# A change to a kernel

A Trainium2 kernel in raw Bass. Each change is traced through the code before it is run; then its result is given, and at the end why.

## The inputs

The reference program's inputs, by name, type and shape:

~~~text
x: float32 [8, 128, 512]
itok_B_3_7: int32 [8]
itok_Bx16_0_63: int32 [8, 16]
itok_B_207_1644: int32 [8]
L0_cond_A: float32 [8, 512, 16]
L0_cond_B: float32 [8, 16, 512]
L0_attn_weight_qkv: float32 [6144, 512]
L0_attn_weight_proj: float32 [512, 4096]
L0_cond2_Wq: float32 [4096, 512]
L0_cond2_Wk: float32 [1024, 512]
L0_cond2_Wv: float32 [1024, 512]
L0_cond2_Wo: float32 [512, 4096]
L0_cond2_q_norm_w: float32 [128]
L0_cond2_k_norm_w: float32 [128]
L0_cond2_k_cache: float32 [64, 32, 8, 128]
L0_cond2_v_cache: float32 [64, 32, 8, 128]
L0_ffn_W_base: float32 [512, 512]
L0_ffn_b_base: float32 [512]
L0_ffn_W_gate: float32 [8, 512]
L0_ffn_A: float32 [8, 16, 512]
L0_ffn_B: float32 [8, 512, 16]
~~~

## The kernel

This version passes the check below. Parts that the changes do not touch are left out, as marked.

~~~python
from contextlib import ExitStack
import numpy as np
import concourse.bass as bass
from concourse import mybir
F32 = mybir.dt.float32
F32R = mybir.dt.float32r
BF16 = mybir.dt.bfloat16
I32 = mybir.dt.int32
U32 = mybir.dt.uint32
ALU = mybir.AluOpType
ACT = mybir.ActivationFunctionType
AX = mybir.AxisListType
P = 128
N = 8
HID = 512
NC_ = HID // P
R = 16
G = 8
HG = 4
NH = G * HG
PAGE = 32
CACHED = 512
KC = CACHED // P
KEYS = CACHED + P
E = 8
# ... lines 26 to 29 left out
QW = HG * P
PW = QW + 2 * P
TILES_W = 10
# ... lines 33 to 35 left out
def block_program(nc, x, ids_adapter, table_pages, cache_len, lora_a, lora_b, w_qkv, w_proj, wq, wk, wv, wo,
# ... lines 37 to 40 left out
    with ctx:
        def at(name, shape, dt, kb):
            return nc.alloc_sbuf_tensor_at(name, shape, dt, offset=base0 + int(kb * KB))
        def sem(name):
            return ctx.enter_context(nc.semaphore(name))
# ... lines 46 to 48 left out
        xin = at("xin", [P, N, HID], F32, 40)
# ... lines 50 to 78 left out
        wo_hi = at("wo_hi", [P, 2, HG, HID], F32R, 48)
        wo_lo = at("wo_lo", [P, 2, HG, HID], F32R, 64)
# ... lines 81 to 85 left out
        qT_hi = at("qT_hi", [P, QW], F32R, 114)
        qT_lo = at("qT_lo", [P, QW], F32R, 116)
        rope_a = at("rope_a", [P, HG + 1, P], F32, 118)
        rope_b = at("rope_b", [P, HG + 1, P], F32, 120.5)
        kT_hi = at("kT_hi", [P, 2, KEYS], F32R, 123)
        kT_lo = at("kT_lo", [P, 2, KEYS], F32R, 128)
        wa_hi = at("wa_hi", [P, 2, NC_, PW], F32R, 136)
        wa_lo = at("wa_lo", [P, 2, NC_, PW], F32R, 160)
        wtile = at("wtile", [P, 2, HID], F32, 184)
        kraw = at("kraw", [P, 2, KC, P], F32, 188)
        vraw = at("vraw", [P, 2, KC, P], F32, 192)
        tab = at("tab", [P, 2, 4, P], F32, 196)
        mask = at("mask", [P, 2, KEYS], BF16, 200)
# ... lines 99 to 121 stand in the diff
        SM = 206.0
        blockmask = at("blockmask", [P, N], F32, SM)
# ... lines 124 to 143 left out
        ps_a = ctx.enter_context(nc.psum_tensor("ps_a", [P, 2 * HID], F32))
        ps_b = ctx.enter_context(nc.psum_tensor("ps_b", [P, 2 * HID], F32))
        ps_t = [ctx.enter_context(nc.psum_tensor(f"ps_t{i}", [P, HID], F32)) for i in range(2)]
        ps_q = ctx.enter_context(nc.psum_tensor("ps_q", [P, HID], F32))
        ps_o = ctx.enter_context(nc.psum_tensor("ps_o", [P, HID], F32))
# ... lines 149 to 156 left out
        x_in = [sem(f"x_in{i}") for i in range(2)]
# ... lines 158 to 173 left out
        tb = sem("tb")
        sin_ok = sem("sin_ok")
        tab_out = sem("tab_out")
        idx_ok = sem("idx_ok")
# ... lines 178 to 185 left out
        y_full = sem("y_full")
        y_done = sem("y_done")
        y_red = sem("y_red")
        fv_full = sem("fv_full")
# ... lines 190 to 196 left out
        zt_done = sem("zt_done")
        out2_full = sem("out2_full")
        out2_done = sem("out2_done")
        xres_in = [sem(f"xres_in{i}") for i in range(2)]
        x2_out = [sem(f"x2_out{i}") for i in range(2)]
        x2t_full = sem("x2t_full")
        x2t_hi = sem("x2t_hi")
        x2t_lo = sem("x2t_lo")
# ... lines 205 to 208 left out
        init3 = sem("init3")
        t_full = sem("t_full")
        t_hi = sem("t_hi")
        t_lo = sem("t_lo")
        s_full = sem("s_full")
        s_read = sem("s_read")
# ... lines 215 to 219 left out
        akv_full = sem("akv_full")
# ... lines 221 to 237 left out
        vc_lo = sem("vc_lo")
        pv_full = sem("pv_full")
        o_hi = sem("o_hi")
        o_lo = sem("o_lo")
        f_full = sem("f_full")
# ... lines 243 to 250 stand in the diff
        g_full = sem("g_full")
        gm = sem("gm")
# ... lines 253 to 255 left out
        ht_full = sem("ht_full")
# ... lines 257 to 261 left out
        x2b = sem("x2b")
        eb_ok = sem("eb_ok")
# ... lines 264 to 272 stand in the diff
        assert PER_G % 2 == 0
# ... lines 274 to 280 stand in the diff
        PAIRS = [(s, tp) for s in range(N) for tp in range(s // 2 + 1)]
        def y_bank(s, end):
            if end:
                return ps_a[:, (s % 2) * HID:(s % 2 + 1) * HID]
            return ps_o if s % 2 == 0 else ps_q
        def w_dst(wa, wo_t, wpar, t):
            one = bass.ds(wpar, 1)
            if t < 6:
                return wa[:, one, :, t * P:(t + 1) * P].rearrange("p a c m -> p (a c) m")
            return wo_t[:, one, :, (t - 6) * P:(t - 5) * P].rearrange("p a h m -> p (a h) m")
        def hi_lo_target(name, g, kpar1, lo):
# ... lines 292 to 298 left out
            if name[0] == "D":
                h = int(name[1])
                return pT[:, 0:KC, h * P:(h + 1) * P], HID
            return w_dst((wa_hi, wa_lo)[lo], (wo_hi, wo_lo)[lo], (g + 1) % 2, int(name[1:])), HID
        def wait_alone(eng, s, value):
            eng.wait_ge(s, value)
            eng.sem_inc(waits_alone, 1)
        block = ctx.enter_context(nc.Block())
# ... lines 307 to 321 stand in the diff
                sp.dma_start(bsel[R * n:R * n + R, :],
                             lora_b[bass.ds(a_id, 1), :, :].rearrange("a r i -> (a r) i")).then_inc(lora_in, 16)
# ... lines 324 to 341 left out
            def load_tables(n, par):
                sp.dma_start(tab[:, par, :, :].rearrange("p a d -> p (a d)"), tab_d[n]).then_inc(tab_in[par], 16)
                sp.dma_start(mask[:, par, 0:CACHED], mask_d[n]).then_inc(tab_in[par], 16)
            def load_wtile(g, t, slot):
                if t < HG:
                    src = wq[bass.ds(g * QW + t * P, P), :]
                elif t == HG:
                    src = wk[bass.ds(g * P, P), :]
                elif t == HG + 1:
                    src = wv[bass.ds(g * P, P), :]
# ... lines 352 to 359 stand in the diff
                        sp.dma_start(mask_d[n], maskall[:, n, :]).then_inc(tab_out, 16)
                sp.wait_ge(out2_done, s + 1)
                sp.dma_start(x2_d[s], x2sb[:, s % 2, :]).then_inc(x2_out[s % 2], 16)
                if s + 2 < N:
                    sp.dma_start(xres[:, s % 2, :], x[s + 2]).then_inc(xres_in[s % 2], 16)
                if s == 5:
# ... lines 366 to 376 stand in the diff
                if not last and n == 0:
                    wait_alone(sp, t_full, base)
                    load_wtile(g + 1, 0, 0)
                    load_wtile(g + 1, 1, 1)
                for name in groups_of(n, last):
                    if name[0] == "W" and int(name[1:]) + 2 < TILES_W:
                        t = int(name[1:])
                        wait_alone(sp, t_full, base + t_index(n, name, last)[0] + 1)
                        load_wtile(g + 1, t + 2, t % 2)
                if not (last and n >= N - 2):
                    wait_alone(sp, s_read, J * 4 + 4 + 2)
                    load_tables((n + 2) % N, n % 2)
            with sp.Fori(0, G - 1) as g:
                for n in range(N):
# ... lines 391 to 404 stand in the diff
                sp.dma_start(x2r[:, n, :], x2_d[n]).then_inc(x2r_in[n], 16)
            for n in range(N):
                sp.wait_ge(fin_done, n + 1)
                sp.dma_start(out[n], fin[:, n % 2, :]).then_inc(fin_out[n % 2], 16)
                if n + 2 < N:
                    sp.dma_start(x2r[:, n % 2, :], x2_d[n + 2]).then_inc(x2r_in[n % 2], 16)
# ... lines 411 to 413 left out
        def _(pool):
            pool.memset(ident[:], 0.0).then_inc(ident_ok, 1)
# ... lines 416 to 467 left out
            def step(g, n, last):
# ... lines 469 to 474 left out
                idx = idx_a if n < N - 2 else idx_b
# ... lines 476 to 484 left out
                if more:
                    wait_alone(pool, vc_lo, J + 1)
# ... lines 487 to 498 left out
            with pool.Fori(0, G - 1) as g:
                for n in range(N):
# ... lines 501 to 513 stand in the diff
        def mm3(pe, o, l_hi, l_lo, r_hi, r_lo, start, stop):
            pe.matmul(o, l_hi, r_lo, start=start, stop=False)
# ... lines 516 to 518 left out
        def _(pe):
            pe.wait_ge(ident_ok, 2)
            for n in range(N):
                pe.wait_ge(x_in[n // 4], 16)
                if n >= 2:
                    pe.wait_ge(xt_act if n % 2 == 0 else xt_dve, n // 2)
                for c in range(NC_):
                    mm = pe.transpose(ps_t[n % 2][:, c * P:(c + 1) * P], xin[:, n, c * P:(c + 1) * P], ident[:])
                mm.then_inc(xt_full, 1)
            pe.wait_ge(lora_in, 32 * N)
            for c in range(NC_):
                mm = pe.transpose(ps_q[:, c * P:(c + 1) * P], bsel[:, c * P:(c + 1) * P], ident[:])
# ... lines 531 to 534 left out
            for h in range(2):
                for c in range(NC_):
                    mm = pe.matmul(ps_a[:, h * HID:(h + 1) * HID], bselT[:, c, :],
# ... lines 538 to 549 left out
                def transposed(i, srcs):
                    pe.wait_ge(t2_done, t0 + i + 1)
                    for c, src in enumerate(srcs):
                        mm = pe.transpose(ps_t[i % 2][:, c * P:(c + 1) * P], src, ident[:])
                    return mm.then_inc(t2_full, 1)
# ... lines 555 to 615 left out
            def z_transposes(k):
                pe.wait_ge(z_done, k + 1)
                for half in range(2):
                    if k >= 1:
                        pe.wait_ge(zt_done, 2 * (k - 1) + half + 1)
                    for i in range(4):
                        g = 4 * half + i
                        mm = pe.transpose(ps_t[half][:, i * P:(i + 1) * P],
# ... lines 624 to 626 left out
            def z_products(k):
                s, tp = PAIRS[k]
                o = ps_o if s % 2 == 0 else ps_q
                if tp == 0 and s >= 2:
                    pe.wait_ge(out2_done, s - 1)
                for g in range(G):
                    if g % 4 == 0:
                        pe.wait_ge(zt_done, 2 * k + g // 4 + 1)
                    mm = pe.matmul(o[:, :], zT_ring[:, k % 2, g, :], fold_v[:, tp, g, :],
                                   start=(tp == 0 and g == 0), stop=(tp == s // 2 and g == G - 1))
                if tp == s // 2:
                    mm.then_inc(out2_full, 1)
            def x2_transposes(s):
                pe.wait_ge(out2_done, s + 1)
                if s >= 2:
                    pe.wait_ge(x2t_lo, s - 1)
                for c in range(NC_):
# ... lines 644 to 649 stand in the diff
                    z_transposes(k + 1)
                z_products(k)
# ... lines 652 to 658 stand in the diff
                for o, i in outs_ins:
                    mm = pe.transpose(ps_t[bank][:, o * P:(o + 1) * P], i, ident[:])
                return mm.then_inc(t_full, 1)
            def w_tile(idx, bank, t, arrivals):
                pe.wait_ge(wt_in[t % 2], arrivals)
                transposed(idx, bank, [(c, wtile[:, t % 2, c * P:(c + 1) * P]) for c in range(NC_)])
            def k_group(idx, bank, g, n):
                pe.wait_ge(kg_in[n % 2], (g * 4 + n // 2 + 1) * 64)
                transposed(idx, bank, [(c, kraw[:, n % 2, c, :]) for c in range(KC)])
            def project_q(n, wpar, cs):
                for c in cs:
                    wh, wl = (w[:, bass.ds(wpar, 1), c, 0:QW].rearrange("p a m -> p (a m)") for w in (wa_hi, wa_lo))
                    mm = mm3(pe, ps_q[:, :], x2T_hi[:, c, n, :], x2T_lo[:, c, n, :], wh, wl, c == 0, c == NC_ - 1)
                if cs[-1] == NC_ - 1:
                    mm.then_inc(aq_full, 1)
            def project_kv(n, wpar):
                for c in range(NC_):
                    wh, wl = (w[:, bass.ds(wpar, 1), c, QW:PW].rearrange("p a m -> p (a m)") for w in (wa_hi, wa_lo))
# ... lines 677 to 692 stand in the diff
            def values(cs, own_group, last_head_group):
                for c in cs:
                    if c == 0:
                        pe.wait_ge(t_lo, last_head_group + 1 + 2)
                    if c == KC:
                        pe.wait_ge(t_lo, own_group + 1 + 2)
                    mm = mm3(pe, ps_o[:, :], v_hi[:, c, :], v_lo[:, c, :], pT_hi[:, c, :], pT_lo[:, c, :],
                             c == 0, c == KC)
                if cs[-1] == KC:
                    mm.then_inc(pv_full, 1)
            def out_proj(wpar, heads):
                for h in heads:
                    wh, wl = (w[:, bass.ds(wpar, 1), h, :].rearrange("p a m -> p (a m)") for w in (wo_hi, wo_lo))
                    mm = mm3(pe, ps_o[:, :], oT_hi[:, h, :], oT_lo[:, h, :], wh, wl, h == 0, h == HG - 1)
# ... lines 707 to 712 stand in the diff
                par = n % 2
                names = groups_of(n, last)
                first = first and n == 0
                nxt = not (last and n == N - 1)
# ... lines 717 to 720 left out
                def idx(name):
                    i, bank = t_index(n, name, last)
                    return base + i, bank
                def scores(h):
                    pe.wait_ge(s_read, J * 4 + h + 1)
# ... lines 726 to 730 left out
                    mm3(pe, s[:, CACHED:KEYS], qT_hi[:, q], qT_lo[:, q], kT_hi[:, par, CACHED:KEYS],
                        kT_lo[:, par, CACHED:KEYS], True, True).then_inc(s_full, 1)
                def probs_group(h):
                    pe.wait_ge(p_dve if h < 2 else p_act, J * 2 + h % 2 + 1)
                    transposed(*idx(f"D{h}"), [(c, sm[:, h, c * P:(c + 1) * P]) for c in range(KC)])
                pe.wait_ge(t_lo, start + (2 if first else 0))
# ... lines 737 to 745 stand in the diff
                    values(range(KC + 1), start - 1, start - 2)
                if nxt:
                    k_group(*idx("K"), g + (n == N - 1), n1)
                    pe.wait_ge(rq_done, J + 1)
                    pe.wait_ge(sqq_done, (J + 1) * HG + 1)
                    if n == N - 1:
                        pe.wait_ge(t_lo, base + t_index(6, "W9", last)[0] + 1 + 2)
# ... lines 753 to 778 left out
                if nxt:
                    pe.wait_ge(s_read, J * 4 + 4 + 2)
                    own_k(J + 1)
                transposed(*idx("DS"), [(h, sm[:, h, CACHED:KEYS]) for h in range(HG)])
            for n in range(N):
                step(0, n, True, False)
            with pe.Fori(1, G - 1) as g:
                for n in range(N):
                    step(g, n, False, False)
# ... lines 788 to 815 stand in the diff
                    mm = pe.transpose(ps_t[n % 2][:, c * P:(c + 1) * P], y[:, n, c * P:(c + 1) * P], ident[:])
                mm.then_inc(yt_full, 1)
            def base_and_gate(n):
                pe.wait_ge(yt_done, n + 1)
                if n >= 2:
                    pe.wait_ge(fin_done, n - 1)
                    pe.wait_ge(hw_done, n - 1)
                for c in range(NC_):
# ... lines 824 to 831 stand in the diff
                    pe.wait_ge(ht_done, n)
                pe.transpose(ps_q[:, 0:P], hw[:, n % 2, :, :].rearrange("p e r -> p (e r)"), ident[:]
                             ).then_inc(ht_full, 1)
                pe.wait_ge(ht_done, n + 1)
# ... lines 836 to 847 stand in the diff
            for n in range(0, N, 2):
                act.wait_ge(xt_full, n + 1)
                act.activation(xT[:, :, n, :], ps_t[0][:, :].rearrange("p (c b) -> p c b", c=NC_), ACT.Copy
                               ).then_inc(xt_act, 1)
            act.wait_ge(xt_dve, N // 2)
            act.sem_inc(t2_done, 2)
            act.sem_inc(fv_even, 1)
# ... lines 855 to 861 left out
            def part_a(g, old=True):
                def copy_group(i):
                    act.wait_ge(t2_full, g * 10 + i + 1)
                    if i < 6:
                        dst, src = wT[:, i, :, :], ps_t[i % 2][:, :].rearrange("p (c b) -> p c b", c=NC_)
                    else:
                        dst, src = wpT[:, i - 6, :], ps_t[i % 2][:, :]
# ... lines 869 to 882 left out
            def soft_exp(i):
                s0, count = SOFT[i]
# ... lines 885 to 892 left out
            for h in range(HG):
                act.wait_ge(fv_full, (G - 1) * 4 + h + 1)
# ... lines 895 to 897 left out
            def x2_hi(s):
                act.wait_ge(x2t_full, s + 1)
                act.activation(x2T_hi[:, :, s, :],
                               ps_b[:, (s % 2) * HID:(s % 2 + 1) * HID].rearrange("p (c b) -> p c b", c=NC_),
                               ACT.Copy).then_inc(x2t_hi, 1)
            for k in range(len(PAIRS)):
# ... lines 904 to 906 left out
                    soft_exp(2)
# ... lines 908 to 919 stand in the diff
                if len(dst.shape) == 3:
                    src = src.rearrange("p (c m) -> p c m", c=dst.shape[1])
                act.activation(dst, src, ACT.Copy).then_inc(t_hi, 1)
            def copy_kv(J):
                act.wait_ge(akv_full, J + 1)
                act.activation(kvown[:, :, :].rearrange("p a d -> p (a d)"), ps_o[:, 0:2 * P], ACT.Copy
# ... lines 926 to 930 left out
            def own_k_hi(J, par):
                act.wait_ge(kt_full, J + 1)
                act.activation(kT_hi[:, par, CACHED:KEYS], ps_k, ACT.Copy).then_inc(kt_hi, 1)
            def squares_q(J, par, heads=range(HG)):
                for h in heads:
                    if h == 0:
                        act.wait_ge(ro_ab, (J + 1) * 3)
                    act.wait_ge(sqq_done, J * HG + h + 1)
# ... lines 939 to 955 stand in the diff
                base = g * PER_G + PRO
                names = groups_of(n, last)
                nxt = not (last and n == N - 1)
# ... lines 959 to 964 stand in the diff
                    act.wait_ge(s_read, J * 4 + h + 1 + 2)
                    act.activation(sm[:, h, :], sm[:, h, :], ACT.Exp, bias=mn[:, h:h + 1], scale=-1.0,
                                   accum_out=den[:, h:h + 1]).then_inc(e_done, 1)
                def own_v_hi():
                    act.wait_ge(kv_copied, J + 1)
                    act.wait_ge(pv_full, J + 1)
                    act.activation(v_hi[:, KC, :], kvown[:, 1, :], ACT.Copy).then_inc(vs_hi, 1)
# ... lines 972 to 978 stand in the diff
                exponentials(1)
                if len(w) > 1:
                    group(w[1])
                if not first:
                    output_hi(J)
# ... lines 984 to 1007 left out
            with act.Fori(1, G - 1) as g:
                for n in range(N):
# ... lines 1010 to 1035 stand in the diff
                act.wait_ge(gm, n + 1)
                act.activation(routes[:, n % 2, 0, :], ps_b[:, (n % 2) * HID + P:(n % 2) * HID + P + E], ACT.Exp,
                               bias=route1[:, n % 2, 0:1], accum_out=route1[:, n % 2, 1:2]).then_inc(ge, 1)
            def hw_copy(n):
# ... lines 1040 to 1047 stand in the diff
                    hw_copy(n - 1)
            hw_copy(N - 1)
        @block.vector
        def _(dve):
# ... lines 1052 to 1207 left out
            def tables():
                dve.wait_ge(sin_ok, 2)
                for which, w in ((0, qn_b), (2, kn_b)):
                    for half in range(2):
                        wh = w[:, 64 * half:64 * half + 64].unsqueeze(1).broadcast_to([P, N, 64])
                        dve.tensor_tensor(tabs[:, :, which, 64 * half:64 * half + 64], cos_t[:], wh, ALU.mult
                                          ).then_inc(tb, 1)
                    dve.scalar_tensor_tensor(out=tabs[:, :, which + 1, 0:64], in0=sin_t[:], scalar=-1.0,
                                             in1=w[:, 64:128].unsqueeze(1).broadcast_to([P, N, 64]),
                                             op0=ALU.mult, op1=ALU.mult).then_inc(tb, 1)
                    dve.tensor_tensor(tabs[:, :, which + 1, 64:128], sin_t[:],
                                      w[:, 0:64].unsqueeze(1).broadcast_to([P, N, 64]), ALU.mult).then_inc(tb, 1)
                for n in range(N):
                    dve.tensor_scalar(maskall[:, n, :], keyidx[:], len_f[:, n:n + 1], MASKED, ALU.is_ge, ALU.mult
                                      ).then_inc(tb, 1)
                assert TB_ANGLES + 8 + N == TB_ALL
# ... lines 1224 to 1231 left out
            z_pair(3)
            soft_sum(2)
# ... lines 1234 to 1255 stand in the diff
            dve.sem_inc(f_done, 1)
            def copy_lo(idx, bank, hi, lo, width=HID):
                dve.wait_ge(t_hi, idx + 1)
                src = ps_t[bank][:, 0:width]
                if len(hi.shape) == 3:
                    src = src.rearrange("p (c m) -> p c m", c=hi.shape[1])
                dve.tensor_tensor(lo, src, hi.bitcast(F32), ALU.subtract).then_inc(t_lo, 1)
            def rope_q_parts(J, par):
# ... lines 1264 to 1267 left out
                dve.tensor_tensor(rope_a[:, 0:HG, :], q, ta, ALU.mult).then_inc(ro_ab, 1)
# ... lines 1269 to 1281 left out
            def rope_k(J, par):
# ... lines 1283 to 1293 left out
                dve.tensor_tensor(rope_a[:, HG, :], rope_a[:, HG, :], rope_b[:, HG, :], ALU.add).then_inc(rk_done, 1)
            tab_g = [0, 0]
# ... lines 1296 to 1326 stand in the diff
                def least(h):
                    wait_alone(dve, s_full, J * 4 + h + 1)
# ... lines 1329 to 1331 left out
                    dve.tensor_tensor_reduce(out=sm[:, h, :], in0=ps_s[h % 2][:, 0:KEYS], in1=mask[:, par, :],
                                             scale=qs[:, par, h:h + 1], scalar=3.0e38, op0=ALU.add, op1=ALU.min,
                                             accum_out=mn[:, h:h + 1]).then_inc(s_read, 1)
# ... lines 1335 to 1337 left out
                def normalise(h):
                    reciprocal(h)
# ... lines 1340 to 1346 stand in the diff
                    group(w[0])
                normalise(0)
# ... lines 1349 to 1351 left out
                if not (first and n < 1):
# ... lines 1353 to 1372 left out
                    group("q")
                group("D3")
# ... lines 1375 to 1380 stand in the diff
                for n in range(N):
                    step(g, n, False, False)
            for n in range(N):
                step(G - 1, n, False, True)
            add_output(G * N - 1, N - 2)
# ... lines 1386 to 1468 left out
~~~

## The check

Each version is built for the chip and then run in the instruction-level simulator with its race detector on. The run must end, and the outputs must be finite and agree with the reference within bounds. A version can fail by a data race, a semaphore race, a deadlock, NaN or inf, wrong values, a read of memory that it has not written, or a refusal by the build. The simulator fills memory that was never written with NaN and refuses most reads of bytes that still belong to an earlier tile.

## Change 1, to the kernel above

~~~diff
--- before.py
+++ after.py
@@ -99,23 +99,25 @@
         v_hi = at("v_hi", [P, KC + 1, P], F32R, 202.5)
         v_lo = at("v_lo", [P, KC + 1, P], F32R, 133)
         squares = at("squares", [P, P], F32, 135.5)
+        w0raw_a = at("w0raw_a", [P, 6, HID], F32, 148)
+        w0raw_b = at("w0raw_b", [P, HG, HID], F32, 172)
         wbraw = at("wbraw", [P, NC_, HID], F32, 136)
         earaw = at("earaw", [P, HID], F32, 144)
         gateraw = at("gateraw", [E, HID], F32, 146)
-        ebraw = at("ebraw", [P, E, NC_, R], F32, 148)
-        wbT = at("wbT", [P, NC_, HID], F32, 150)
-        gaT = at("gaT", [P, NC_, P + E], F32, 158)
-        ebT = at("ebT", [P, HID], F32, 161)
-        yT = at("yT", [P, 2, NC_, P], F32, 163)
-        hw = at("hw", [P, 2, E, R], F32, 167)
-        hwT = at("hwT", [P, 2, P], F32, 168)
-        bias_b = at("bias_b", [P, HID], F32, 169)
-        x2r = at("x2r", [P, 2, HID], F32, 171)
-        fin = at("fin", [P, 2, HID], F32, 175)
+        ebraw = at("ebraw", [P, E, NC_, R], F32, 160)
+        ebj = at("ebj", [P, NC_, E, R], F32, 162)
+        wbT = at("wbT", [P, NC_, HID], F32, 164)
+        gaT = at("gaT", [P, NC_, P + E], F32, 48)
+        ebT = at("ebT", [P, HID], F32, 50.5)
+        bias_b = at("bias_b", [P, HID], F32, 53)
+        x2r = at("x2r", [P, 2, HID], F32, 64)
+        fin = at("fin", [P, 2, HID], F32, 68)
+        yT = at("yT", [P, 2, NC_, P], F32, 148)
+        hw = at("hw", [P, 2, E, R], F32, 152)
+        hwT = at("hwT", [P, 2, P], F32, 153)
         routes = at("routes", [P, 2, 8, E], F32, 179)
         pairs = at("pairs", [P, 2, 4, E, E], F32, 179.5)
         route1 = at("route1", [P, 2, 4], F32, 181.5)
-        ebj = at("ebj", [P, NC_, E, R], F32, 32 - 16)
         before = at("before", [P, E, E], F32, 182)
         ident = at("ident", [P, P], F32, 205)
         zl = at("zl", [P, N, R], F32, 205.5)
@@ -243,8 +245,12 @@
         f_done = sem("f_done")
         ix_ok = sem("ix_ok")
         lw_in = sem("lw_in")
-        lt_full = sem("lt_full")
-        lt_done = sem("lt_done")
+        bias_in = sem("bias_in")
+        base_full = sem("base_full")
+        w0_in = sem("w0_in")
+        w0_full = sem("w0_full")
+        w0_hi = sem("w0_hi")
+        w0_lo = sem("w0_lo")
         x2r_in = [sem(f"x2r_in{i}") for i in range(2)]
         yt_full = sem("yt_full")
         yt_done = sem("yt_done")
@@ -264,9 +270,12 @@
         waits_alone = sem("waits_alone")
         W_FIRST = {0: 0, 1: 1, 2: 3, 3: 4, 4: 6, 5: 7, 6: 9}
         W_COUNT = {0: 1, 1: 2, 2: 1, 3: 2, 4: 1, 5: 2, 6: 1, 7: 0}
-        PRO = TILES_W + 2
+        PRO = HG + 2
         def groups_of(n, last):
-            w = [] if last else [f"W{W_FIRST[n] + i}" for i in range(W_COUNT[n])] if W_COUNT[n] else []
+            if last:
+                w = [f"L{i}" for i in range(7) if i // 2 + 1 == n]
+            else:
+                w = [f"W{W_FIRST[n] + i}" for i in range(W_COUNT[n])] if W_COUNT[n] else []
             nxt = not (last and n == N - 1)
             return w + ["K"] * nxt + ["D0", "D1", "D2"] + ["q"] * nxt + ["D3", "DS"]
         PER_G = sum(len(groups_of(n, False)) for n in range(N))
@@ -274,7 +283,8 @@
         def t_index(n, name, last):
             i = sum(len(groups_of(m, last)) for m in range(n)) + groups_of(n, last).index(name)
             return i, (PRO + i) % 2
-        LATE_DMAS = 3 + E + 1
+        LATE_DMAS = 3 + E
+        K_W0 = 9
         TB_ALL = 32
         TB_ANGLES = 16
         SOFT = [(0, 2), (2, 2), (4, 4)]
@@ -307,15 +317,15 @@
         @block.sync
         def _(sp):
             sp.dma_start(id_sb[:], ids_adapter.rearrange("(o n) -> o n", o=1)).then_inc(id_in, 16)
+            for h in range(2):
+                sp.dma_start(xin[:, 4 * h:4 * h + 4, :], x[4 * h:4 * h + 4].rearrange("n b i -> b n i")
+                             ).then_inc(x_in[h], 16)
             sp.dma_start(len_i[:], cache_len.rearrange("(o n) -> o n", o=1).broadcast_to([P, N])).then_inc(small_in, 16)
             sp.dma_start(freqs[:], freq_d.broadcast_to([P, 64])).then_inc(small_in, 16)
             sp.dma_start(qn_b[:], q_norm.rearrange("(o d) -> o d", o=1).broadcast_to([P, P])).then_inc(small_in, 16)
             sp.dma_start(kn_b[:], k_norm.rearrange("(o d) -> o d", o=1).broadcast_to([P, P])).then_inc(small_in, 16)
             sp.dma_start(pages[:], table_pages.rearrange("(o n) k -> o (n k)", o=1).broadcast_to([P, N * 16])
                          ).then_inc(pages_in, 16)
-            for h in range(2):
-                sp.dma_start(xin[:, 4 * h:4 * h + 4, :], x[4 * h:4 * h + 4].rearrange("n b i -> b n i")
-                             ).then_inc(x_in[h], 16)
             sp.wait_ge(id_in, 16)
             for n in range(N):
                 a_id = sp.value_load(id_sb[0:1, n:n + 1], min_val=0, max_val=7)
@@ -352,8 +362,13 @@
                 else:
                     src = wo[(t - 6) * P:(t - 5) * P, bass.ds(g * QW, QW)]
                 sp.dma_start(wtile[:, slot, :], src).then_inc(wt_in[slot], 16)
+            sp.wait_ge(y_full, 8 * G)
+            sp.wait_ge(fv_full, HG * G)
+            sp.dma_start(w0raw_a[:, 0:HG, :], wq[0:QW, :].rearrange("(t p) i -> p t i", p=P)).then_inc(w0_in, 16)
+            sp.dma_start(w0raw_a[:, HG, :], wk[0:P, :]).then_inc(w0_in, 16)
+            sp.dma_start(w0raw_a[:, HG + 1, :], wv[0:P, :]).then_inc(w0_in, 16)
             for s in range(N):
-                if s == 2:
+                if s == 3:
                     sp.wait_ge(tb, TB_ALL)
                     for n in range(N):
                         sp.dma_start(tab_d[n], tabs[:, n, :, :].rearrange("p a d -> p (a d)")).then_inc(tab_out, 16)
@@ -366,11 +381,8 @@
                     sp.wait_ge(tab_out, 32 * N)
                     load_tables(0, 0)
                     load_tables(1, 1)
-                    load_wtile(0, 0, 0)
-                    load_wtile(0, 1, 1)
-            for t in range(2, TILES_W):
-                sp.wait_ge(t_full, t - 1)
-                load_wtile(0, t, t % 2)
+                    sp.wait_ge(idx_ok, 5)
+                    sp.dma_start(w0raw_b[:], wo[:, 0:QW].rearrange("(t p) e -> p t e", p=P)).then_inc(w0_in, 16)
             def step(g, n, last):
                 J = g * N + n
                 base = g * PER_G + PRO
@@ -391,14 +403,17 @@
                     step(g, n, False)
             for n in range(N):
                 step(G - 1, n, True)
-            sp.wait_ge(f_full, N * G)
-            sp.dma_start(wbraw[:], w_base.rearrange("(t p) i -> p t i", p=P)).then_inc(lw_in, 16)
-            sp.dma_start(earaw[:], ex_a.rearrange("e r i -> (e r) i")).then_inc(lw_in, 16)
-            sp.dma_start(gateraw[:], w_gate).then_inc(lw_in, 16)
-            for e in range(E):
-                sp.dma_start(ebraw[:, e, :, :].rearrange("p j r -> p (j r)"),
-                             ex_b[e].rearrange("(p j) r -> p (j r)", j=NC_)).then_inc(lw_in, 16)
-            sp.dma_start(bias_b[:], b_base.rearrange("(o i) -> o i", o=1).broadcast_to([P, HID])).then_inc(lw_in, 16)
+                if n == 0:
+                    sp.wait_ge(akv_full, N * (G - 1))
+                    sp.dma_start(wbraw[:], w_base.rearrange("(t p) i -> p t i", p=P)).then_inc(lw_in, 16)
+                    sp.dma_start(earaw[:], ex_a.rearrange("e r i -> (e r) i")).then_inc(lw_in, 16)
+                    sp.dma_start(gateraw[:], w_gate).then_inc(lw_in, 16)
+                    for e in range(E):
+                        sp.dma_start(ebraw[:, e, :, :].rearrange("p j r -> p (j r)"),
+                                     ex_b[e].rearrange("(p j) r -> p (j r)", j=NC_)).then_inc(lw_in, 16)
+                    sp.wait_ge(f_full, N * (G - 1))
+                    sp.dma_start(bias_b[:], b_base.rearrange("(o i) -> o i", o=1).broadcast_to([P, HID])
+                                 ).then_inc(bias_in, 16)
             for i in range(2):
                 sp.wait_ge(x2_out[i], 16 * (N // 2))
             for n in range(2):
@@ -501,13 +516,16 @@
                     step(g, n, False)
             for n in range(N):
                 step(G - 1, n, True)
+                if n == 0:
+                    pool.wait_ge(lw_in, 16 * LATE_DMAS)
+                    pool.tensor_copy(ebj[:, :, :, :], ebraw[:, :, :, :].rearrange("p e j r -> p j e r")
+                                     ).then_inc(eb_ok, 1)
             pool.wait_ge(f_full, N * G)
             pool.memset(before[:], 1.0).then_inc(bias_ok, 1)
             pool.wait_ge(bias_ok, 1)
             pool.affine_select(out=before[:], in_=before[:], compare_op=ALU.is_gt, fill=0.0, base=0,
                                pattern=[[1, E], [-1, E]], channel_multiplier=0).then_inc(bias_ok, 1)
-            pool.wait_ge(lw_in, 16 * LATE_DMAS)
-            pool.tensor_copy(ebj[:, :, :, :], ebraw[:, :, :, :].rearrange("p e j r -> p j e r")).then_inc(eb_ok, 1)
+            pool.wait_ge(bias_in, 16)
             for n in range(N):
                 pool.wait_ge(x2r_in[n % 2], 16 * (n // 2 + 1))
                 pool.tensor_tensor(x2r[:, n % 2, :], x2r[:, n % 2, :], bias_b[:], ALU.add).then_inc(x2b, 1)
@@ -644,6 +662,16 @@
                     mm = pe.transpose(ps_b[:, (s % 2) * HID + c * P:(s % 2) * HID + (c + 1) * P],
                                       x2sb[:, s % 2, c * P:(c + 1) * P], ident[:])
                 mm.then_inc(x2t_full, 1)
+            def w0_transposes(t):
+                if t == 0:
+                    pe.wait_ge(w0_in, 48)
+                    pe.wait_ge(y_done, 8 * G + 2)
+                if t >= 2:
+                    pe.wait_ge(w0_lo, t - 1)
+                for c in range(NC_):
+                    mm = pe.transpose(ps_a[:, (t % 2) * HID + c * P:(t % 2) * HID + (c + 1) * P],
+                                      w0raw_a[:, t, c * P:(c + 1) * P], ident[:])
+                mm.then_inc(w0_full, 1)
             z_transposes(0)
             for k in range(len(PAIRS)):
                 if k + 1 < len(PAIRS):
@@ -652,7 +680,8 @@
                 s, tp = PAIRS[k]
                 if tp == 0 and s >= 1:
                     x2_transposes(s - 1)
-            x2_transposes(N - 1)
+                if 0 <= k - K_W0 < 6:
+                    w0_transposes(k - K_W0)
             pe.sem_inc(pv_full, 1)
             def transposed(idx, bank, outs_ins):
                 pe.wait_ge(t_lo, idx + 1)
@@ -677,16 +706,18 @@
                     mm = mm3(pe, ps_o[:, 0:2 * P], x2T_hi[:, c, n, :], x2T_lo[:, c, n, :], wh, wl,
                              c == 0, c == NC_ - 1)
                 mm.then_inc(akv_full, 1)
-            pe.wait_ge(zt_done, 2 * len(PAIRS))
-            for t in range(TILES_W):
-                w_tile(t, t % 2, t, 16 * (t // 2 + 1))
-            pe.wait_ge(x2t_lo, N)
-            pe.wait_ge(t_lo, 2 + TILES_W)
+            pe.wait_ge(w0_lo, 6)
+            pe.wait_ge(x2t_lo, 1)
+            pe.wait_ge(out2_done, N - 1)
+            project_kv(0, 0)
+            x2_transposes(N - 1)
             project_q(0, 0, range(NC_))
-            project_kv(0, 0)
-            k_group(TILES_W, TILES_W % 2, 0, 0)
+            pe.wait_ge(w0_in, 64)
+            for t in range(HG):
+                transposed(t, t % 2, [(c, w0raw_b[:, c, t * P:(t + 1) * P]) for c in range(NC_)])
+            k_group(HG, HG % 2, 0, 0)
             pe.wait_ge(rq_done, 1)
-            transposed(TILES_W + 1, (TILES_W + 1) % 2, [(h, rope_a[:, h, :]) for h in range(HG)])
+            transposed(HG + 1, (HG + 1) % 2, [(h, rope_a[:, h, :]) for h in range(HG)])
             def own_k(J):
                 pe.wait_ge(rk_done, J + 1)
                 pe.transpose(ps_k, rope_a[:, HG, :], ident[:]).then_inc(kt_full, 1)
@@ -707,6 +738,22 @@
                 if heads[-1] == HG - 1:
                     mm.then_inc(f_full, 1)
             own_k(0)
+            def late_group(i, bank, t):
+                if t == 0:
+                    pe.wait_ge(lw_in, 16 * LATE_DMAS)
+                if t < NC_:
+                    transposed(i, bank, [(c, wbraw[:, t, c * P:(c + 1) * P]) for c in range(NC_)])
+                elif t == 4:
+                    transposed(i, bank, [(c, earaw[:, c * P:(c + 1) * P]) for c in range(NC_)])
+                elif t == 5:
+                    pe.wait_ge(t_lo, i + 1)
+                    for c in range(NC_):
+                        mm = pe.transpose(ps_t[bank][:, c * P:c * P + E], gateraw[:, c * P:(c + 1) * P],
+                                          ident[0:E, 0:E])
+                    mm.then_inc(t_full, 1)
+                else:
+                    pe.wait_ge(eb_ok, 1)
+                    transposed(i, bank, [(j, ebj[:, j, :, :].rearrange("p e r -> p (e r)")) for j in range(NC_)])
             def step(g, n, first, last):
                 J = g * N + n
                 base = g * PER_G + PRO
@@ -737,9 +784,11 @@
                 scores(0)
                 scores(1)
                 for name in names:
+                    if name[0] == "L":
+                        late_group(*idx(name), int(name[1:]))
                     if name[0] == "W":
                         t = int(name[1:])
-                        w_tile(*idx(name), t, (g + 1) * (16 * TILES_W // 2) + 16 * (t // 2 + 1))
+                        w_tile(*idx(name), t, g * (16 * TILES_W // 2) + 16 * (t // 2 + 1))
                 if not first:
                     pe.wait_ge(f_done, J)
                     pe.wait_ge(vc_lo, J)
@@ -788,28 +837,10 @@
             for n in range(N):
                 step(G - 1, n, False, True)
             end = (G - 1) * PER_G + PRO + sum(len(groups_of(n, True)) for n in range(N))
-            pe.wait_ge(f_done, G * N)
-            pe.wait_ge(vc_lo, G * N)
-            values(range(KC + 1), end - 1, end - 2)
-            pe.wait_ge(o_lo, G * N)
-            out_proj((G - 1) % 2, range(HG))
-            pe.wait_ge(lw_in, 16 * (3 + E + 1))
-            pe.wait_ge(t_lo, 2 + PRO + PER_G * (G - 1) + sum(len(groups_of(n, True)) for n in range(N)))
-            def late(i, outs_ins, k=P, m=P):
-                if i >= 2:
-                    pe.wait_ge(lt_done, i - 1)
-                for o, src in outs_ins:
-                    mm = pe.transpose(ps_t[i % 2][0:m, o * P:o * P + k], src, ident[0:k, 0:k])
-                mm.then_inc(lt_full, 1)
-            for ot in range(NC_):
-                late(ot, [(c, wbraw[:, ot, c * P:(c + 1) * P]) for c in range(NC_)])
-            late(4, [(c, earaw[:, c * P:(c + 1) * P]) for c in range(NC_)])
-            late(5, [(c, gateraw[:, c * P:(c + 1) * P]) for c in range(NC_)], k=E)
-            pe.wait_ge(eb_ok, 1)
-            late(6, [(j, ebj[:, j, :, :].rearrange("p e r -> p (e r)")) for j in range(NC_)])
-            pe.wait_ge(lt_done, 7)
-            pe.wait_ge(f_done, N * G + 1)
             def y_transposes(n):
+                pe.wait_ge(f_done, N * (G - 1) + n + 2)
+                if n < 2:
+                    pe.wait_ge(t_lo, end + n + 1)
                 if n >= 2:
                     pe.wait_ge(yt_done, n - 1)
                 for c in range(NC_):
@@ -824,8 +855,9 @@
                     pe.matmul(ps_b[:, (n % 2) * HID:(n % 2) * HID + P + E], yT[:, n % 2, c, :], gaT[:, c, :],
                               start=(c == 0), stop=(c == NC_ - 1)).then_inc(g_full, 1)
                 for c in range(NC_):
-                    pe.matmul(ps_a[:, (n % 2) * HID:(n % 2 + 1) * HID], yT[:, n % 2, c, :], wbT[:, c, :],
-                              start=(c == 0), stop=False)
+                    mm = pe.matmul(ps_a[:, (n % 2) * HID:(n % 2 + 1) * HID], yT[:, n % 2, c, :], wbT[:, c, :],
+                                   start=(c == 0), stop=False)
+                mm.then_inc(base_full, 1)
             def experts(n):
                 pe.wait_ge(hw_done, n + 1)
                 if n >= 1:
@@ -836,12 +868,19 @@
                 pe.matmul(ps_a[:, (n % 2) * HID:(n % 2 + 1) * HID], hwT[:, n % 2, :], ebT[:, :],
                           start=False, stop=True).then_inc(d_full, 1)
             y_transposes(0)
-            for n in range(N):
+            pe.wait_ge(f_done, G * N)
+            pe.wait_ge(vc_lo, G * N)
+            values(range(KC + 1), end - 1, end - 2)
+            y_transposes(1)
+            pe.wait_ge(s_read, G * N * HG + 2)
+            base_and_gate(0)
+            pe.wait_ge(o_lo, G * N)
+            out_proj((G - 1) % 2, range(HG))
+            for n in range(1, N):
                 if n + 1 < N:
                     y_transposes(n + 1)
                 base_and_gate(n)
-                if n >= 1:
-                    experts(n - 1)
+                experts(n - 1)
             experts(N - 1)
         @block.scalar
         def _(act):
@@ -908,12 +947,19 @@
                 s, tp = PAIRS[k]
                 if tp == 0 and s >= 2:
                     x2_hi(s - 2)
-                if k == 1:
+                if 0 <= k - K_W0 < 6:
+                    t = k - K_W0
+                    if t == 0:
+                        act.wait_ge(tb, TB_ALL)
+                    act.wait_ge(w0_full, t + 1)
+                    act.activation(w_dst(wa_hi, wo_hi, 0, t),
+                                   ps_a[:, (t % 2) * HID:(t % 2 + 1) * HID].rearrange("p (c m) -> p c m", c=NC_),
+                                   ACT.Copy).then_inc(w0_hi, 1)
+                if k == 2:
                     act.wait_ge(tb, TB_ANGLES)
                     act.activation(sin_t[:], sin_t[:], ACT.Sin).then_inc(sin_ok, 1)
                     act.activation(cos_t[:], cos_t[:], ACT.Sin).then_inc(sin_ok, 1)
             x2_hi(N - 2)
-            x2_hi(N - 1)
             def copy_hi(idx, bank, dst, width=HID):
                 act.wait_ge(t_full, idx + 1)
                 src = ps_t[bank][:, 0:width]
@@ -939,17 +985,34 @@
                     act.activation(squares[:], ps_q[:, h * P:(h + 1) * P], ACT.Square, accum_out=ss[:, par, h:h + 1]
                                    ).then_inc(sqq_done, 1)
             act.sem_inc(sqq_done, 1)
-            for t in range(TILES_W):
-                copy_hi(t, t % 2, w_dst(wa_hi, wo_hi, 0, t))
             copy_kv(0)
             square_k(0, 0)
+            x2_hi(N - 1)
+            for t in range(HG):
+                copy_hi(t, t % 2, w_dst(wa_hi, wo_hi, 0, 6 + t))
+            for i in range(2):
+                act.wait_ge(x2_out[i], 16 * (N // 2))
             squares_q(0, 0)
-            copy_hi(TILES_W, TILES_W % 2, kT_hi[:, 0, 0:CACHED])
-            copy_hi(TILES_W + 1, (TILES_W + 1) % 2, qT_hi[:, :])
+            copy_hi(HG, HG % 2, kT_hi[:, 0, 0:CACHED])
+            copy_hi(HG + 1, (HG + 1) % 2, qT_hi[:, :])
             own_k_hi(0, 0)
             def output_hi(count):
                 act.wait_ge(pv_full, count + 1)
                 act.activation(oT_hi[:, :, :].rearrange("p h m -> p (h m)"), ps_o[:, :], ACT.Copy).then_inc(o_hi, 1)
+            def late_copy(idx, bank, i):
+                act.wait_ge(t_full, idx + 1)
+                b = ps_t[bank]
+                if i < 4:
+                    dst, src = wbT[:, :, i * P:(i + 1) * P], b[:, :].rearrange("p (c m) -> p c m", c=NC_)
+                elif i == 4:
+                    dst, src = gaT[:, :, 0:P], b[:, :].rearrange("p (c m) -> p c m", c=NC_)
+                elif i == 5:
+                    dst = gaT[:, :, P:P + E]
+                    src = b[:, :].rearrange("p (c m) -> p c m", c=NC_)[:, :, 0:E]
+                else:
+                    dst = ebT[:, :].rearrange("p (o j) -> p j o", j=NC_)
+                    src = b[:, :].rearrange("p (j o) -> p j o", j=NC_)
+                act.activation(dst, src, ACT.Copy).then_inc(t_hi, 1)
             def step(g, n, first, last):
                 first = first and n == 0
                 J = g * N + n
@@ -959,6 +1022,9 @@
                 kpar1 = 1 - n % 2
                 def group(name):
                     i, bank = t_index(n, name, last)
+                    if name[0] == "L":
+                        late_copy(base + i, bank, int(name[1:]))
+                        return
                     dst, width = hi_lo_target(name, g, kpar1, 0)
                     copy_hi(base + i, bank, dst, width)
                 def exponentials(h):
@@ -972,7 +1038,7 @@
                 def normalise(h):
                     act.wait_ge(r_done, J * 4 + h + 1)
                     act.activation(sm[:, h, :], sm[:, h, :], ACT.Copy, scale=rd[:, h:h + 1]).then_inc(p_act, 1)
-                w = [m for m in names if m[0] == "W"]
+                w = [m for m in names if m[0] in "WL"]
                 exponentials(0)
                 if w:
                     group(w[0])
@@ -1010,26 +1076,11 @@
                     step(g, n, False, False)
             for n in range(N):
                 step(G - 1, n, False, True)
-            output_hi(G * N)
-            for i in range(7):
-                act.wait_ge(lt_full, i + 1)
-                b = ps_t[i % 2]
-                if i < 4:
-                    dst, src = wbT[:, :, i * P:(i + 1) * P], b[:, :].rearrange("p (c m) -> p c m", c=NC_)
-                elif i == 4:
-                    dst, src = gaT[:, :, 0:P], b[:, :].rearrange("p (c m) -> p c m", c=NC_)
-                elif i == 5:
-                    dst = gaT[:, :, P:P + E]
-                    src = b[:, :].rearrange("p (c m) -> p c m", c=NC_)[:, :, 0:E]
-                else:
-                    dst = ebT[:, :].rearrange("p (o j) -> p j o", j=NC_)
-                    src = b[:, :].rearrange("p (j o) -> p j o", j=NC_)
-                act.activation(dst, src, ACT.Copy).then_inc(lt_done, 1)
             def y_copy(n):
                 act.wait_ge(yt_full, n + 1)
                 if n >= 2:
                     act.wait_ge(g_full, NC_ * (n - 1))
-                    act.wait_ge(ht_full, n - 1)
+                    act.wait_ge(base_full, n - 1)
                 act.activation(yT[:, n % 2, :, :].rearrange("p c m -> p (c m)"), ps_t[n % 2][:, :], ACT.Copy
                                ).then_inc(yt_done, 1)
             def gate_exp(n):
@@ -1040,8 +1091,10 @@
                 act.wait_ge(ht_full, n + 1)
                 act.activation(hwT[:, n % 2, :], ps_q[:, 0:P], ACT.Copy).then_inc(ht_done, 1)
             y_copy(0)
+            output_hi(G * N)
+            y_copy(1)
             for n in range(N):
-                if n + 1 < N:
+                if 2 <= n + 1 < N:
                     y_copy(n + 1)
                 gate_exp(n)
                 if n >= 1:
@@ -1234,22 +1287,23 @@
             for k in range(len(PAIRS)):
                 if 4 <= k + 2 < len(PAIRS):
                     z_pair(k + 2)
-                if k == 0:
-                    angles()
-                if k == 1:
-                    tables()
                 s, tp = PAIRS[k]
                 if tp == 0 and s >= 2:
                     x2_low(s - 2)
                 if tp == s // 2:
                     x2_sum(s)
+                if k == 1:
+                    angles()
+                if k == 3:
+                    tables()
+                if 0 <= k - K_W0 < 6:
+                    t = k - K_W0
+                    dve.wait_ge(w0_hi, t + 1)
+                    dve.tensor_tensor(w_dst(wa_lo, wo_lo, 0, t),
+                                      ps_a[:, (t % 2) * HID:(t % 2 + 1) * HID].rearrange("p (c m) -> p c m", c=NC_),
+                                      w_dst(wa_hi, wo_hi, 0, t).bitcast(F32), ALU.subtract).then_inc(w0_lo, 1)
             x2_low(N - 2)
             x2_low(N - 1)
-            for i in range(2):
-                dve.wait_ge(x2_out[i], 16 * (N // 2))
-            dve.wait_ge(x2t_full, N)
-            dve.memset(y[:], 0.0).then_inc(init3, 1)
-            dve.wait_ge(init3, 1)
             dve.wait_ge(zt_done, 2 * len(PAIRS))
             dve.sem_inc(t_lo, 2)
             dve.sem_inc(s_read, 2)
@@ -1296,31 +1350,41 @@
             def tab_count(J, par):
                 g, n = tab_g
                 return (g * 4 + n // 2 + 1) * 32
-            for t in range(TILES_W):
-                copy_lo(t, t % 2, w_dst(wa_hi, wo_hi, 0, t), w_dst(wa_lo, wo_lo, 0, t))
             rope_q_parts(0, 0)
             rope_q(0)
+            for t in range(HG):
+                copy_lo(t, t % 2, w_dst(wa_hi, wo_hi, 0, 6 + t), w_dst(wa_lo, wo_lo, 0, 6 + t))
             rope_k(0, 0)
-            copy_lo(TILES_W, TILES_W % 2, kT_hi[:, 0, 0:CACHED], kT_lo[:, 0, 0:CACHED])
-            copy_lo(TILES_W + 1, (TILES_W + 1) % 2, qT_hi[:, :], qT_lo[:, :])
+            for i in range(2):
+                dve.wait_ge(x2_out[i], 16 * (N // 2))
+            dve.wait_ge(x2t_full, N)
+            copy_lo(HG, HG % 2, kT_hi[:, 0, 0:CACHED], kT_lo[:, 0, 0:CACHED])
+            copy_lo(HG + 1, (HG + 1) % 2, qT_hi[:, :], qT_lo[:, :])
             own_k_lo(0, 0)
             def output_lo(count):
                 dve.wait_ge(o_hi, count)
                 dve.tensor_tensor(oT_lo[:, :, :].rearrange("p h m -> p (h m)"), ps_o[:, :],
                                   oT_hi[:, :, :].rearrange("p h m -> p (h m)").bitcast(F32), ALU.subtract
                                   ).then_inc(o_lo, 1)
-            def add_output(count, m):
+            def add_output(count, m, new=False):
                 dve.wait_ge(f_full, count)
-                dve.tensor_tensor(y[:, m, :], ps_o[:, :], y[:, m, :], ALU.add).then_inc(f_done, 1)
+                if new:
+                    dve.tensor_copy(y[:, m, :], ps_o[:, :]).then_inc(f_done, 1)
+                else:
+                    dve.tensor_tensor(y[:, m, :], ps_o[:, :], y[:, m, :], ALU.add).then_inc(f_done, 1)
             def step(g, n, first, last):
                 J = g * N + n
                 base = g * PER_G + PRO
                 par = n % 2
                 names = groups_of(n, last)
                 nxt = not (last and n == N - 1)
-                w = [m for m in names if m[0] == "W"]
+                w = [m for m in names if m[0] in "WL"]
                 def group(name):
                     i, bank = t_index(n, name, last)
+                    if name[0] == "L":
+                        dve.wait_ge(t_hi, base + i + 1)
+                        dve.sem_inc(t_lo, 1)
+                        return
                     hi, width = hi_lo_target(name, g, 1 - par, 0)
                     lo, _ = hi_lo_target(name, g, 1 - par, 1)
                     copy_lo(base + i, bank, hi, lo, width)
@@ -1340,7 +1404,9 @@
                     dve.wait_ge(r_done, J * 4 + h + 1)
                     dve.tensor_scalar(sm[:, h, :], sm[:, h, :], rd[:, h:h + 1], None, ALU.mult).then_inc(p_dve, 1)
                 if not (first and n < 2):
-                    add_output(J - 1, (n - 2) % N)
+                    add_output(J - 1, (n - 2) % N, first)
+                if first and n == 3:
+                    dve.wait_ge(init3, 1)
                 least(0)
                 least(1)
                 if w:
@@ -1375,6 +1441,8 @@
                 if nxt:
                     own_k_lo(J + 1, 1 - par)
                 group("DS")
+                if first and n == 2:
+                    dve.memset(y[:, N - 2:N, :], 0.0).then_inc(init3, 1)
             for n in range(N):
                 step(0, n, True, False)
             with dve.Fori(1, G - 1) as g:
~~~

### Trace

1. Hunks in order.
- SBUF map: adds w0raw_a and w0raw_b; moves ebraw, ebj, wbT, gaT, ebT, bias_b, x2r, fin, yT, hw, hwT.
- Semaphores: lt_full and lt_done go; bias_in, base_full, w0_in, w0_full, w0_hi, w0_lo come.
- groups_of and PRO: PRO is HG + 2; the last group gains L0..L6 on ps_t.
- LATE_DMAS is 3 + E; K_W0 = 9.
- sync: x loads move up; w0raw loads added; the prologue wtile loop goes; late loads move into step (G-1, 0); bias gets bias_in.
- pool: ebj copy moves into the last group.
- tensor: w0_transposes on ps_a, a new prologue, late_group, a new tail with y_transposes(0) before the last values.
- scalar: w0 copies, new prologue order, late_copy, new tail.
- vector: w0_lo subtracts, angles/tables later, y set by tensor_copy or a small memset, L groups only increment t_lo.

2. SBUF places. wa_hi is 24 KB at 136: parity 0 is 136..148, parity 1 is 148..160. wa_lo parity 0 is 160..172, parity 1 is 172..184. w0raw_a (12 KB) fills wa_hi parity 1, and w0raw_b (8 KB) lies at 172..180 in wa_lo parity 1. Do the g = 0 tiles overwrite their own source? They go to parity 0 (`w_dst(wa_hi, wo_hi, 0, t)`). Parity 1 is first written by the W0 group of step 0, whose t_full comes from PE after the prologue transposes. Closed. What part A kept at 148 and 172 is in lines left out.

3. Late buffers. wbraw, earaw and gateraw (136..148) and ebraw, ebj, wbT (160..172) lie in parity 0, last used for g = 6. SP issues their loads after step(G-1, 0), which waits `s_read, J * 4 + 4 + 2` with J = 56, and then akv_full 56. The scores of J = 56 follow the projections of J = 55 on PE, and the Trainium skill states that matmuls complete in program order. Eleven loads give 176 on lw_in, the amount PE and pool wait for. gaT, ebT and bias_b are at 48..55, in wo_hi parity 0 (48..56). bias_b waits `f_full, N * (G - 1)`; gaT and ebT are written after t_full of L4 and later, which follow out_proj of J = 55. Closed. yT, hw and hwT at 148..154 are in parity 1, last read for J = 63 before the final step.

4. w0 pipeline. At k = 9, PE waits w0_in 48 and `y_done, 8 * G + 2`, then writes ps_a half 0. ACT at k = 9 waits TB_ALL (DVE sends it at k = 3, after sin_ok from ACT's k = 2, which needs TB_ANGLES from DVE's k = 1) and w0_full 1. DVE waits w0_hi 1. At t = 2, PE waits w0_lo 1 before reusing half 0; at t = 5 it waits w0_lo 4. Every producer is earlier in its own queue. Six tiles give w0_lo 6, as awaited before project_kv. Closed.

5. Prologue. project_kv(0, 0) writes ps_o after `out2_done, N - 1`, so s = 6 is drained; project_q writes ps_q after x2_transposes(7), which waits out2_done 8. Could DVE and ACT cross? DVE runs rope_q(0) before its four copy_lo, while ACT runs squares_q(0, 0) after its four copy_hi. If rope_q waited for squares_q there would be a cycle through t_lo. The q scale enters as `scale=qs[:, par, h:h + 1]` at the scores, so the printed lines do not show rope_q needing the squares; its body is partly left out. Groups 0..5 are four wo tiles, K and q, which matches PRO = 6.

6. y initial values. With first true, steps 2..7 copy rows 0..5 of y. Rows 6 and 7 get zeros after DS of step 2 and are added to in g = 1. DVE waits init3 at step 3. Closed.

7. Group count. In the last group n = 0 has 7 names; n = 1, 2, 3 have 9; n = 4 has 8; n = 5, 6 have 7; n = 7 has 5 (D0, D1, D2, D3, DS). The sum is 61. PER_G is 56 + 10 = 66. Hence `end` = 7 * 66 + 6 + 61 = 529, an odd number. Without the seven L names the sum would be 54, an even number.

8. t_lo starts at 2 (`dve.sem_inc(t_lo, 2)`) and rises by 1 per group, L groups included through `dve.sem_inc(t_lo, 1)`. After groups 0..i it is i + 3. The final values call agrees: `pe.wait_ge(t_lo, own_group + 1 + 2)` with own_group = 528 waits 531. `transposed` waits idx + 1, so group idx - 2, the previous user of that bank, is drained.

9. Banks at the end. `return i, (PRO + i) % 2` gives the last DS, i = 60 and index 528, bank 0. D3, index 527, is in bank 1. Next on PE is y_transposes(0), which writes `ps_t[n % 2]`, bank 0. Its waits are `f_done, N * (G - 1) + n + 2` = 58 and `t_lo, end + n + 1` = 530. 530 is reached when DVE finishes D3, index 527. Is DS drained by then? That needs 531.

10. Can another edge order it? f_done 58 is reached in DVE's step J = 58, far earlier. `n >= 2` is false, so there is no yt_done wait. The step ends with `transposed(*idx("DS"), ...)`, which waits t_lo 529 only, and no printed line stands between it and `y_transposes(0)`. The next wait that covers DS is in values(), after the y transposes. So PE may write ps_t0 while ACT's copy_hi of DS (gated by t_full 529) and DVE's copy_lo (gated by t_hi 529) still read it. Both readers run after the DS transposes, and PE's waits for f_done 58 and t_lo 530 cover neither of them, so neither is ordered before the y write. A skill page says TensorE writing a bank while VectorE or ScalarE reads it is a collision that the hardware does not arbitrate; it could also replace the probabilities that own_group 528 delivers.

11. y_transposes(1), bank 1, waits 531, although its previous user is D3 (needs 530). The two waits fit an even `end`; with an odd one the banks are crossed and the n = 0 wait is one short. A slow PE would not remove the missing edge.

12. Remaining tail. y_copy(1) comes after output_hi(G * N), and PE issues values before y_transposes(1), so no cycle is visible. base_and_gate(0) writes ps_a and ps_b after `s_read, G * N * HG + 2`. For n >= 2, yT reuse waits g_full and base_full. Pool's `before` waits f_full 64, after out_proj. DVE's tail is left out.

13. Weighing. No earlier certain fault appears in the prologue or in the steps; the possible cycle of step 5 rests on an unseen body. The missing order on ps_t0 between DS's two readers and the first y transpose follows from printed counts and holds on every schedule. The forecast is a data race on that PSUM bank, with wrong values the lesser alternative.

Verdict before the run: it fails with a data race (chance of passing: 5 in 100).

### Result

The version failed with a data race.

~~~text
PsumBankConflict: PSUM bank conflict (core 0): PE WRITE(ps_t0) and the earlier Activation READ(ps_t0) both use PSUM bank 4, partitions 0-31, and nothing orders them: the earlier instruction is Activation instruction #1711 and engine PE is only synchronized with Activation instructions through #1710.
Prior Instruction I-8765 : ACT Activation wait:S[t_full]>=529 out=[dt.float32r@pT_hi_84_set+2048:[[2560, 128], [1, 512]]] in=[dt.float32@ps_t0_set:[[512, 128], [1, 512]], 0, 1, 0] func=ActivationFunctionType.Copy  update:S[t_hi]++1
Current Instruction I-6744 :  PE Matmult wait:S[t_lo]>=530 out=[dt.float32@ps_t0_set:[[512, 128], [1, 128]]] in=[dt.float32@ident_125_set:[[128, 128], [1, 128]], dt.float32@y_81_set:[[4096, 128], [1, 128]]] start_tensor_calc=True stop_tensor_calc=True is_transpose=True tile_size=(128, 128) tile_position=(0, 0) 
~~~

## Trying a fix

Steps 9 to 11 found it: Activation's t_full 529 copy is the last DS, PE's t_lo 530 wait is y_transposes(0), both on ps_t0. The repair can give bank 0 the count 531 and bank 1 530; correcting the wait leaves y_copy's banks alone.

~~~diff
--- before.py
+++ after.py
@@ -841,5 +841,5 @@
                 pe.wait_ge(f_done, N * (G - 1) + n + 2)
                 if n < 2:
-                    pe.wait_ge(t_lo, end + n + 1)
+                    pe.wait_ge(t_lo, end + 2 - n)
                 if n >= 2:
                     pe.wait_ge(yt_done, n - 1)
~~~

With `end` 529, `end + 2 - n` gives 531 for n = 0 and 530 for n = 1. DVE reaches 531 only after its DS copy, which follows Activation's, so both readers are finished. The DS transposes are already issued and values waits for 531 anyway, so no cycle is added. The first fault may hide another in the tail, whose DVE part is left out; that is the main risk. Chance of passing: 83 in 100.

The patched version gave wrong values.

~~~text
output 0 (8, 128, 512): relative error 8.173e-01 (under 2e-2 is asked for); farthest at (5, 35, 313): 141.89999389648438 for -174.6479034423828
~~~

### A second try, on top of the first

The first fault is gone: no race is reported and the run reaches the comparison. It hid wrong values in output 0, relative error 8.173e-01. `w0raw_b` holds `wo[:, 0:QW]` as "(t p) e -> p t e", so its middle index is a block of output rows. `load_wtile` fetches rows `(t - 6) * P` for a tile, and its transposes step c over the columns; `w_dst` puts c on the head axis and t on the output columns. The new prologue transposes `w0raw_b[:, c, t * P:(t + 1) * P]`, row block c and column block t, so off-diagonal blocks of group 0's wo change places for every n. The source must be row block t, column block c, as `w0raw_a[:, t, c * P:(c + 1) * P]` and `wbraw[:, t, c * P:(c + 1) * P]` already have it.

~~~diff
--- before.py
+++ after.py
@@ -715,5 +715,5 @@
             pe.wait_ge(w0_in, 64)
             for t in range(HG):
-                transposed(t, t % 2, [(c, w0raw_b[:, c, t * P:(t + 1) * P]) for c in range(NC_)])
+                transposed(t, t % 2, [(c, w0raw_b[:, t, c * P:(c + 1) * P]) for c in range(NC_)])
             k_group(HG, HG % 2, 0, 0)
             pe.wait_ge(rq_done, 1)
~~~

Each of the four transposes then delivers, at head c and output columns of t, the same block that the removed wtile path delivered. Reads stay inside `w0raw_b`, already covered by the w0_in 64 wait, and no count, bank or place changes, so no new race is expected. Wrong wo in one of eight groups, followed by the gate, can explain a large error. A second value fault in left-out lines remains possible. Chance of passing: 92 in 100.

The patched version passed the check.

The first patched run confirms that the race is cured; the second, with both patches in, that the wo index was the remaining value fault (not run on a chip). The counts 531 and 530 are what each bank needs. What is given up is an overlap: with y 0 in ps_t1, free at 530, its transposes could start before DS is drained. The n = 1 wait can no longer block, since 531 has already passed.

## Why change 1 failed

TensorE writing a bank and quadrant while ScalarE reads it is not arbitrated, and colliding reads return wrong data; the rule comes from the message and the Trainium skill's PSUM page. A chip's results could be wrong whenever the two overlap (not run).

Before the change, a wait for the drain of all groups and then `pe.wait_ge(lt_done, 7)` stood before the first y transpose.

The second fault's rule is that a reader must take a staged tile along the axis on which its load put it; no ordering check sees a wrong index that stays inside bytes which a wait already covers. Before the change, `load_wtile` brought one row block at a time, and `w_tile` stepped c over its columns.

The trace in hindsight. The forecast was right. Steps 7 to 10 decided it.

Step 10 is false in "The next wait that covers DS is in values()": `pe.wait_ge(f_done, G * N)` comes before it, and f_done 64 comes from `add_output(G * N - 1, N - 2)`, after DVE's DS. It still follows `y_transposes(0)`, so the finding stands.

Step 13 is false in "No earlier certain fault appears in the prologue": the wo index was wrong there, and the run with the race cured failed on values. Step 5 counted "four wo tiles" without checking the index.

Steps 2, 5 and 12 left points to omitted lines. The failing run got past the prologue to the wait for 530, so the cycle that step 5 feared is not there. The patched version leaves those omitted lines as they were and passed, so none of these points fails the check.

To carry over. When a change alters how many groups alternate between two PSUM banks, recompute the parity of the final index and check that each later user's bank matches the count it waits for. When a staged load is reshaped, also check that its reader indexes the tile dimension where the load wrote it.
